# A change to a kernel

A Trainium2 kernel in raw Bass. Each change is traced through the code before it is run; then its result is given, and at the end why.

## The kernel

This version passes the check below. Parts that the changes do not touch are left out, as marked.

~~~python
import concourse.bass as bass
from concourse import mybir
from contextlib import ExitStack
def preln_gat_gcn_lstm_kernel(
    nc: bass.Bass,
    x: bass.AP,
    adj: bass.AP,
    adj_t: bass.AP,
    w_gat: bass.AP,
    w_gat_t: bass.AP,
    a_gat: bass.AP,
    w_gcn0: bass.AP,
# ... lines 13 to 20 left out
):
# ... lines 22 to 24 left out
    ACT = mybir.ActivationFunctionType
    B, N, D = x.shape
    P = 128
    assert D == P and N == 2 * P
    TILES = B * N // P
    PAIRS = B // 2
    NODES = B * N
    QUARTER = TILES // 4
    PN = 2 * N
    EPS = 1e-5
# ... lines 35 to 40 stand in the diff
    out_v = out.rearrange("b (u p) f -> p (b u) f", p=P)
    ctx = ExitStack()
    with ctx:
        def sb(name, shape, dt=fp32):
            return ctx.enter_context(nc.sbuf_tensor(name, shape, dt))
# ... lines 46 to 59 stand in the diff
        wext = sb("wext", [P, D + 1])
        wa2 = sb("wa2", [P, P])
        wt = sb("wt", [P, D])
        a12 = sb("a12", [P, 2])
# ... lines 64 to 97 stand in the diff
        psT = ps[:, 0, :]
        psW = ps[:, 1:3, 0:2 * (D + 1)]
        psS = ps[:, 3, :]
        psPT = ps[:, 4:6, :]
        psA = ps[:, 6:8, 0:2 * (D + 2)]
        x_in = [sem(f"x_in{c}") for c in range(4)]
        gat_w_in = sem("gat_w_in")
        adj_in = sem("adj_in")
        gcn_w_in = sem("gcn_w_in")
# ... lines 107 to 114 stand in the diff
        stats_ok = sem("stats_ok")
        ln_ok = sem("ln_ok")
        dve_step = sem("dve_step")
        a_y = sem("a_y")
        a_T = sem("a_T")
        a_hT = sem("a_hT")
        a_W = sem("a_W")
        a_S = sem("a_S")
        a_wh = sem("a_wh")
        a_t = sem("a_t")
        a_bias = sem("a_bias")
# ... lines 126 to 157 stand in the diff
                body(0)
# ... lines 159 to 170 stand in the diff
                    eng.wait_ge(s, n)
            else:
                eng.wait_ge(s, n)
        LSTM = [(1, 2), (2, 4), (3, 4), (4, 8)]
        def lstm_shape(p, nb):
            return N // p, nb * (N // p), B // (2 * nb)
        def gates_of(p):
            return GATES * p - 1
        gate_base, act_base, h_base = {}, {}, {}
        g0 = a0 = h0 = 0
# ... lines 181 to 186 left out
        h_total = h0
# ... lines 188 to 203 left out
        def _(sp):
# ... lines 205 to 210 left out
            with sp.Fori(0, PAIRS) as q:
                sp.wait_ge(d_out, q + 1)
                sp.dma_start(out_v[:, bass.ds(q * 4, 4), :], xs[:, bass.ds(q * 4, 4), :]).then_inc(stored, 16)
            sp.wait_ge(stored, 16 * PAIRS)
        @block.gpsimd
        def _(pool):
            n = 0
            def done(ins):
                nonlocal n
# ... lines 220 to 328 stand in the diff
                                    after(act, c_h[par], h_n, 0)
                                nc.scalar.activation(lw[:, par, g, 0:cols], ps[:, 4 * par + g, 0:cols],
# ... lines 331 to 339 stand in the diff
            n = 0
            def done(ins):
                nonlocal n
# ... lines 343 to 415 stand in the diff
                    nc.vector.reciprocal(rinv[:, :].rearrange("p (b u) -> p b u", b=2),
# ... lines 417 to 448 stand in the diff
                        ins = nc.vector.scalar_tensor_tensor(dst, ps[:, s, :], 0.0, hi.bitcast(fp32), ALU.max,
# ... lines 450 to 461 stand in the diff
                def one(it):
                    s_n = 0
                    for k in range(p):
                        for par in range(2):
                            a_n = it * (gates_of(p) + p) + (act_base[p] + (0 if k == 0 else 4 + 5 * (k - 1)))
                            row = lambda r: lw[:, par, r, 0:cols]
                            def own(ins):
                                nonlocal s_n
                                s_n += 1
                                ins.then_inc(dve_step, 1)
                                dve.wait_ge(dve_step, it * per + (steps + s_n))
                            dve.wait_ge(c_act[par], a_n + 2)
                            if k == 0:
                                nc.vector.tensor_tensor(row(R_C), row(I), row(G), ALU.mult).then_inc(c_cell[par], 1)
                                dve.wait_ge(c_act[par], a_n + 4)
                            else:
                                own(nc.vector.tensor_tensor(row(R_IG), row(I), row(G), ALU.mult))
                                dve.wait_ge(c_act[par], a_n + 3)
                                own(nc.vector.tensor_tensor(row(R_C), row(F), row(R_C), ALU.mult))
                                nc.vector.tensor_tensor(row(R_C), row(R_C), row(R_IG), ALU.add
                                                        ).then_inc(c_cell[par], 1)
                                dve.wait_ge(c_act[par], a_n + 5)
                            own(nc.vector.tensor_tensor(row(R_H), row(O), row(R_TC), ALU.mult))
                            if k == p - 1:
                                hi = window_cols(h_hi, p, nb, it * 2 + par, k)
                                lo = window_cols(h_lo, p, nb, it * 2 + par, k)
                                src = like_cols(lw[:, par, R_H, :], p, nb)
                            else:
                                hi, lo = s_hi[:, par, 0:cols], s_lo[:, par, 0:cols]
                                src = row(R_H)
                            own(nc.vector.tensor_copy(hi, src))
                            nc.vector.tensor_tensor(lo, src, hi.bitcast(fp32), ALU.subtract).then_inc(c_h[par], 1)
# ... lines 494 to 587 stand in the diff
                            for u in range(2):
                                c = slice((2 * b + u) * P, (2 * b + u + 1) * P)
# ... lines 590 to 600 stand in the diff
                nw, cols, its = lstm_shape(p, nb)
                def one(it):
                    for k in range(p):
                        for par in range(2):
                            chunk = it * 2 + par
                            gates = [I, G, O] if k == 0 else [I, G, F, O]
                            if k == 0 and par == 0 and idx > 0:
                                pp, pnb = LSTM[idx - 1]
# ... lines 609 to 615 stand in the diff
                            for g in gates:
                                ins = product(dst(g), w(0, g), v, True, k == 0)
                                if k == 0:
                                    ins.then_inc(c_gate[par], 1)
                            if k > 0:
                                pe.wait_ge(c_h[par], it * p + (h_base[p] + k))
                                hv = (s_hi[:, par, 0:cols], s_lo[:, par, 0:cols])
                                for g in gates:
# ... lines 624 to 637 stand in the diff
    import concourse.bacc as bacc
    from concourse import mybir
    from concourse.bass_utils import run_bass_kernel_spmd
    x, adj, W = np.asarray(x), np.asarray(adj), np.asarray(L0_gnn_W)
    weight = lambda w: np.ascontiguousarray(np.asarray(w).transpose(2, 0, 1))
    bias = lambda b: np.ascontiguousarray(np.asarray(b).reshape(4, 4, 128).transpose(2, 0, 1))
    ins = {
        "x": x, "adj": adj, "adj_t": np.ascontiguousarray(adj.T), "w_gat": W, "w_gat_t": np.ascontiguousarray(W.T),
        "a_gat": np.ascontiguousarray(np.asarray(L0_gnn_a).reshape(2, 128).T), "w_gcn0": np.asarray(L1_gnn_Wg0), "b_gcn0": np.asarray(L1_gnn_bg0),
        "w_gcn1": np.asarray(L1_gnn_Wg1), "b_gcn1": np.asarray(L1_gnn_bg1), "w_ih_t": weight(L1_gnn_Wih),
# ... lines 648 to 658 left out
~~~

## The check

Each version is built for the chip and then run in the instruction-level simulator with its race detector on. The run must end, and the outputs must be finite and agree with the reference within bounds. A version can fail by a data race, a semaphore race, a deadlock, NaN or inf, wrong values, a read of memory that it has not written, or a refusal by the build. The simulator fills memory that was never written with NaN and refuses most reads of bytes that still belong to an earlier tile. The race detector takes semaphore waits and drains, with what follows from them, as order. Queue order serves between TensorE's matmuls and transposes, except in the row-tile case below; on another engine it does not order a compute instruction's write after an earlier compute instruction's read, whatever the distance. It also counts as data races, when nothing orders them, two engines on one PSUM bank and 32-partition quadrant, reads included; two matmuls from different row tiles of one tiling mode into one bank and quadrant; and two Pool instructions in which different Q7 cores both read or both write the same 16 partitions, the cores being counted from each operand's start partition. A wait on an engine's compute instruction covers its earlier compute instructions. Most reads of SBUF or PSUM bytes last written under another tensor's name are refused, padding included.

## Change 1, to the kernel above

~~~diff
--- before.py
+++ after.py
@@ -35,6 +35,7 @@
     SLOPE = 0.2
     MASKED = -1e30
     SKIPS = 4
+    GCN_LOADS = 10
     GATES = 4
     I, F, G, O = range(GATES)
     x_v = x.rearrange("b (u p) f -> p (b u) f", p=P)
@@ -46,14 +47,14 @@
         def sem(name):
             return ctx.enter_context(nc.semaphore(name))
         xs = sb("xs", [P, TILES, D])
-        h_hi = sb("h_hi", [P, NODES], fp32r)
-        h_lo = sb("h_lo", [P, NODES], fp32r)
         wl_hi = sb("wl_hi", [P, 2, SKIPS, GATES * D], fp32r)
         wl_lo = sb("wl_lo", [P, 2, SKIPS, GATES * D], fp32r)
         work = sb("work", [P, 8192])
         s_hi = sb("s_hi", [P, 4, 512], fp32r)
         s_lo = sb("s_lo", [P, 4, 512], fp32r)
-        wh = sb("wh", [P, 2, 4, D + 2])
+        v_norm = sb("v_norm", [P, 4, D])
+        adj_raw = sb("adj_raw", [P, 2, N])
+        adjT_raw = sb("adjT_raw", [P, 2, N])
         adj_neg = sb("adj_neg", [P, 2, N])
         adjT_hi = sb("adjT_hi", [P, 2, N], fp32r)
         adjT_lo = sb("adjT_lo", [P, 2, N], fp32r)
@@ -64,34 +65,43 @@
         wg_raw = sb("wg_raw", [P, 2, D])
         wg_hi = sb("wg_hi", [P, 2, D], fp32r)
         wg_lo = sb("wg_lo", [P, 2, D], fp32r)
-        brow = sb("brow", [64, 2, 512], fp32r)
-        ones64 = sb("ones64", [64, P], fp32r)
+        b_raw = sb("b_raw", [96, 2, D])
+        b_full = sb("b_full", [96, 2, D])
+        b0_parts = sb("b0_parts", [96, D], fp32r)
+        b1_parts = sb("b1_parts", [64, 4, D], fp32r)
+        rs_full = sb("rs_full", [P, N])
+        rs_parts = sb("rs_parts", [96, N], fp32r)
+        ones = sb("ones", [P, P], fp32r)
         ident = sb("ident", [P, P])
+        ident_r = sb("ident_r", [P, P], fp32r)
         bl_raw = sb("bl_raw", [P, 2, SKIPS * GATES])
         bl = sb("bl", [P, SKIPS * GATES])
         stats = sb("stats", [P, 2, TILES, 6])
-        mean = sb("mean", [P, 2, TILES])
-        rstd = sb("rstd", [P, 2, TILES])
+        shift = sb("shift", [P, 2, TILES])
+        scale = sb("scale", [P, 2, TILES])
         ln_a = sb("ln_a", [P, TILES])
         ln_b = sb("ln_b", [P, TILES])
         ln_c = sb("ln_c", [P, TILES])
         half = sb("half", [P, TILES])
-        m2 = sb("m2", [P, 2, 4])
+        m2 = sb("m2", [P, 3, 4])
         vtop = sb("vtop", [P, 4])
         vneg = sb("vneg", [P, 4])
         negm = sb("negm", [P, 4])
-        ebias = sb("ebias", [P, 2, 4, 2])
-        e_low = sb("e_low", [P, 4, N])
+        ebias = sb("ebias", [P, 3, 4, 2])
         rinv = sb("rinv", [P, 4])
+        with ExitStack() as early:
+            def sb_early(name, shape):
+                return early.enter_context(nc.sbuf_tensor(name, shape, fp32))
+            hT = sb_early("hT", [P, 512])
+            score = sb_early("score", [P, 3, 4, N])
+            e_one = sb_early("e_one", [P, 4, N])
+            e_low = sb_early("e_low", [P, 4, N])
+            prob = sb_early("prob", [P, 4, N])
+            pT = sb_early("pT", [P, 4, N])
+            wh = sb_early("wh", [P, 3, 4, D + 2])
+        h_hi = sb("h_hi", [P, NODES], fp32r)
+        h_lo = sb("h_lo", [P, NODES], fp32r)
         wraw = work[:, 0:4096].rearrange("p (w s g) -> p w s g", w=2, s=SKIPS)
-        tt = work[:, 4096:6144].rearrange("p (q k j) -> p q k j", q=2, k=4)
-        pT = work[:, 6144:7168].rearrange("p (k i) -> p k i", k=4)
-        yn = work[:, 7168:7680].rearrange("p (k f) -> p k f", k=4)
-        hT = work[:, 7680:8192]
-        braw = work[0:64, 4096:5120].rearrange("p (l n) -> p l n", l=2)
-        bhi = work[0:64, 5120:6144].rearrange("p (l n) -> p l n", l=2)
-        araw = work[:, 6144:6656].rearrange("p (u n) -> p u n", u=2)
-        araw2 = work[:, 6656:7168].rearrange("p (u n) -> p u n", u=2)
         lw = work[:, :].rearrange("p (q r n) -> p q r n", q=2, r=8)
         R_C, R_TC, R_IG, R_H = 4, 5, 6, 7
         ps = ctx.enter_context(nc.psum_tensor("ps", [P, 8, 512], fp32))
@@ -107,8 +117,12 @@
         lstm_w_in = sem("lstm_w_in")
         ident_ok = sem("ident_ok")
         pool_step = sem("pool_step")
-        braw_zero = sem("braw_zero")
-        consts_ok = sem("consts_ok")
+        b_zero = sem("b_zero")
+        ones_ok = sem("ones_ok")
+        rs_ps = sem("rs_ps")
+        rs_ok = sem("rs_ok")
+        adjT_ok = sem("adjT_ok")
+        b_ok = sem("b_ok")
         wa_ps = sem("wa_ps")
         wa_ok = sem("wa_ok")
         wl_ok = sem("wl_ok")
@@ -126,32 +140,30 @@
         a_exp = sem("a_exp")
         a_P = sem("a_P")
         a_PT = sem("a_PT")
-        a_pTa = sem("a_pTa")
-        a_pTd = sem("a_pTd")
+        a_pT = sem("a_pT")
         a_att = sem("a_att")
         a_x1 = sem("a_x1")
-        b_y = sem("b_y")
-        b_mm = [sem(f"b_mm{s}") for s in range(5)]
+        b_v = sem("b_v")
+        b_mm = [None] + [sem(f"b_mm{s}") for s in range(1, 5)]
         b_hi = [sem(f"b_hi{s}") for s in range(5)]
         b_lo = [sem(f"b_lo{s}") for s in range(5)]
         c_gate = [sem(f"c_gate{q}") for q in range(2)]
         c_act = [sem(f"c_act{q}") for q in range(2)]
         c_cell = [sem(f"c_cell{q}") for q in range(2)]
         c_h = [sem(f"c_h{q}") for q in range(2)]
-        d_h = sem("d_h")
         d_T = sem("d_T")
         d_out = sem("d_out")
         stored = sem("stored")
         def ticks(eng, depth, unroll, body):
             lead = depth + 1 + (PAIRS - depth - 1) % unroll
             for t in range(lead):
-                body(t, t % 2, lambda s, t=t: 0 <= t - s < PAIRS)
+                body(t, t, lambda s, t=t: 0 <= t - s < PAIRS)
             if PAIRS > lead:
                 with eng.Fori(0, (PAIRS - lead) // unroll) as it:
                     for k in range(unroll):
-                        body(it * unroll + (lead + k), (lead + k) % 2, lambda s: True)
+                        body(it * unroll + (lead + k), lead + k, lambda s: True)
             for t in range(PAIRS, PAIRS + depth):
-                body(t, t % 2, lambda s, t=t: 0 <= t - s < PAIRS)
+                body(t, t, lambda s, t=t: 0 <= t - s < PAIRS)
         def lstm_rounds(eng, p, its, body):
             first = 0
             if p == LSTM[0][0]:
@@ -159,12 +171,6 @@
                 first = 1
             with eng.Fori(first, its) as it:
                 body(it)
-        def pairs_two_by_two(eng, body):
-            for par in range(2):
-                body(par, par)
-            with eng.Fori(1, PAIRS // 2) as it:
-                for par in range(2):
-                    body(it * 2 + par, par)
         def after(eng, s, n, least):
             if isinstance(n, int):
                 if n > least:
@@ -220,109 +226,148 @@
                 n += 1
                 ins.then_inc(pool_step, 1)
                 pool.wait_ge(pool_step, n)
+            done(nc.gpsimd.memset(b_raw[:, :, :], 0.0))
+            nc.gpsimd.nop().then_inc(b_zero, 1)
             done(nc.gpsimd.memset(ident[:, :], 0.0))
             nc.gpsimd.affine_select(out=ident[:, :], in_=ident[:, :], compare_op=ALU.not_equal, fill=1.0, base=0,
                                     pattern=[[-1, P]], channel_multiplier=1).then_inc(ident_ok, 1)
+            nc.gpsimd.memset(wh[:, :, :, D + 1:D + 2], 1.0)
+            nc.gpsimd.memset(ones[:, :].bitcast(fp32), 1.0).then_inc(ones_ok, 1)
             done(nc.gpsimd.memset(half[:, :], -0.5))
-            def norm_scale(which, lo, cnt, steps, count):
-                st = stats[:, which, lo:lo + cnt, :]
+            def norm_scale(which, c):
+                nonlocal n
+                lo = c * QUARTER
+                st = stats[:, which, lo:lo + QUARTER, :]
                 me, qe, mo, qo = st[:, :, 1], st[:, :, 2], st[:, :, 4], st[:, :, 5]
-                a, b, c = (v[:, 0:cnt] for v in (ln_a, ln_b, ln_c))
-                sub = [
-                    lambda: nc.gpsimd.tensor_tensor(a, me, mo, ALU.add),
-                    lambda: nc.gpsimd.tensor_scalar(mean[:, which, lo:lo + cnt], a, 0.5, 0.0, ALU.mult, ALU.add),
-                    lambda: nc.gpsimd.tensor_tensor(b, me, mo, ALU.subtract),
-                    lambda: nc.gpsimd.tensor_tensor(c, b, b, ALU.mult),
-                    lambda: nc.gpsimd.tensor_scalar(c, c, 0.25, EPS, ALU.mult, ALU.add),
-                    lambda: nc.gpsimd.tensor_tensor(b, qe, qo, ALU.add),
-                    lambda: nc.gpsimd.tensor_scalar(b, b, 1.0 / D, 0.0, ALU.mult, ALU.add),
-                    lambda: nc.gpsimd.tensor_tensor(a, b, c, ALU.add),
-                    lambda: nc.gpsimd.tensor_tensor(rstd[:, which, lo:lo + cnt], a, half[:, 0:cnt], ALU.pow),
-                ]
-                for k, f in enumerate(sub[:-1]):
-                    f().then_inc(pool_step, 1)
-                    pool.wait_ge(pool_step, steps + (k + 1))
-                sub[-1]().then_inc(ln_ok, 1)
-                pool.wait_ge(ln_ok, count)
-                return len(sub) - 1
-            pool.wait_ge(stats_ok, TILES)
-            n += norm_scale(0, 0, TILES, n, 1)
+                a, b, d = (v[:, 0:QUARTER] for v in (ln_a, ln_b, ln_c))
+                sc, sh = scale[:, which, lo:lo + QUARTER], shift[:, which, lo:lo + QUARTER]
+                done(nc.gpsimd.tensor_tensor(b, me, mo, ALU.subtract))
+                done(nc.gpsimd.tensor_tensor(d, b, b, ALU.mult))
+                done(nc.gpsimd.tensor_scalar(d, d, 0.25, EPS, ALU.mult, ALU.add))
+                done(nc.gpsimd.tensor_tensor(b, qe, qo, ALU.add))
+                done(nc.gpsimd.tensor_scalar(b, b, 1.0 / D, 0.0, ALU.mult, ALU.add))
+                done(nc.gpsimd.tensor_tensor(a, b, d, ALU.add))
+                done(nc.gpsimd.tensor_tensor(sc, a, half[:, 0:QUARTER], ALU.pow))
+                done(nc.gpsimd.tensor_tensor(b, me, mo, ALU.add))
+                done(nc.gpsimd.tensor_scalar(b, b, -0.5, 0.0, ALU.mult, ALU.add))
+                nc.gpsimd.tensor_tensor(sh, b, sc, ALU.mult).then_inc(ln_ok, 1)
+                pool.wait_ge(ln_ok, which * 4 + c + 1)
+            for c in range(4):
+                pool.wait_ge(stats_ok, (c + 1) * QUARTER)
+                norm_scale(0, c)
+            pool.wait_ge(adj_in, 32)
+            done(nc.gpsimd.tensor_copy(adjT_hi[:, :, :], adjT_raw[:, :, :]))
+            nc.gpsimd.tensor_tensor(adjT_lo[:, :, :], adjT_raw[:, :, :], adjT_hi[:, :, :].bitcast(fp32),
+                                    ALU.subtract).then_inc(adjT_ok, 1)
+            pool.wait_ge(gcn_w_in, GCN_LOADS * 16)
+            done(nc.gpsimd.tensor_copy(wg_hi[:, :, :], wg_raw[:, :, :]))
+            nc.gpsimd.tensor_tensor(wg_lo[:, :, :], wg_raw[:, :, :], wg_hi[:, :, :].bitcast(fp32), ALU.subtract)
+            nc.gpsimd.tensor_copy(ident_r[:, :], ident[:, :])
+            nc.gpsimd.tensor_tensor(bl[:, :], bl_raw[:, 0], bl_raw[:, 1], ALU.add)
+            done(nc.gpsimd.tensor_copy(b_full[:, :, :].bitcast(fp32r), b_raw[:, :, :]))
+            done(nc.gpsimd.tensor_copy(b0_parts[0:32], b_full[0:32, 0]))
+            done(nc.gpsimd.tensor_tensor(b0_parts[32:64], b_raw[32:64, 0], b_full[32:64, 0], ALU.subtract))
+            done(nc.gpsimd.tensor_copy(b0_parts[64:96], b_full[64:96, 0]))
+            for k in range(4):
+                done(nc.gpsimd.tensor_copy(b1_parts[0:32, k], b_full[0:32, 1]))
+                done(nc.gpsimd.tensor_tensor(b1_parts[32:64, k], b_raw[32:64, 1], b_full[32:64, 1], ALU.subtract))
+            nc.gpsimd.nop().then_inc(b_ok, 1)
             pool.wait_ge(lstm_w_in, 32)
             for w in range(2):
                 done(nc.gpsimd.tensor_copy(wl_hi[:, w], wraw[:, w]))
                 nc.gpsimd.tensor_tensor(wl_lo[:, w], wraw[:, w], wl_hi[:, w].bitcast(fp32),
                                         ALU.subtract).then_inc(wl_ok, 1)
+                pool.wait_ge(wl_ok, w + 1)
             for c in range(4):
                 pool.wait_ge(stats_ok, TILES + (c + 1) * QUARTER)
-                n += norm_scale(1, c * QUARTER, QUARTER, n, c + 2)
+                norm_scale(1, c)
         @block.scalar
         def _(act):
             act.dma_start(wext[:, 0:D], w_gat).then_inc(gat_w_in, 16)
             act.dma_start(wt[:, :], w_gat_t).then_inc(gat_w_in, 16)
             act.dma_start(a12[:, :], a_gat).then_inc(gat_w_in, 16)
-            act.dma_start(araw, adj.rearrange("(u p) n -> p u n", p=P)).then_inc(adj_in, 16)
-            act.dma_start(araw2, adj_t.rearrange("(u p) n -> p u n", p=P)).then_inc(adj_in, 16)
+            act.dma_start(adj_raw[:, :, :], adj.rearrange("(u p) n -> p u n", p=P)).then_inc(adj_in, 16)
+            act.dma_start(adjT_raw[:, :, :], adj_t.rearrange("(u p) n -> p u n", p=P)).then_inc(adj_in, 16)
             act.dma_start(wg_raw[:, 0], w_gcn0).then_inc(gcn_w_in, 16)
             act.dma_start(wg_raw[:, 1], w_gcn1).then_inc(gcn_w_in, 16)
-            act.wait_ge(braw_zero, 1)
-            for l, b in enumerate((b_gcn0, b_gcn1)):
-                for r in (0, 32):
-                    for k in range(4):
-                        act.dma_start(braw[r:r + 1, l, k * D:(k + 1) * D],
-                                      b.rearrange("(o f) -> o f", o=1)).then_inc(gcn_w_in, 16)
             act.dma_start(bl_raw[:, 0], b_ih_t.rearrange("f s g -> f (s g)")).then_inc(gcn_w_in, 16)
             act.dma_start(bl_raw[:, 1], b_hh_t.rearrange("f s g -> f (s g)")).then_inc(gcn_w_in, 16)
-            def phase_a(t, par, live):
-                if live(4):
-                    act.wait_ge(a_PT, t - 3)
-                    after(act, a_att, t - 4, 0)
-                    nc.scalar.activation(pT[:, 0:2, :].rearrange("p k i -> p (k i)"), psPT[:, 0, :],
-                                         ACT.Copy).then_inc(a_pTa, 1)
-                if live(3):
-                    pp = (par + 1) % 2
-                    act.wait_ge(a_t, t - 2)
-                    act.wait_ge(a_bias, t - 2)
-                    after(act, a_P, t - 3, 0)
-                    for k in range(4):
-                        nc.scalar.activation(e_low[:, k], tt[:, pp, k], ACT.Exp, scale=SLOPE,
-                                             bias=ebias[:, pp, k, 1:2])
-                        ins = nc.scalar.activation(tt[:, pp, k], tt[:, pp, k], ACT.Exp,
-                                                   bias=ebias[:, pp, k, 0:1])
-                    ins.then_inc(a_exp, 1)
+            act.wait_ge(b_zero, 1)
+            for l, b in enumerate((b_gcn0, b_gcn1)):
+                for r in (0, 32, 64):
+                    act.dma_start(b_raw[r:r + 1, l, :], b.rearrange("(o f) -> o f", o=1)).then_inc(gcn_w_in, 16)
+            def normalise(which, q, s_v):
+                for k in range(4):
+                    i = q * 4 + k
+                    ins = nc.scalar.activation(v_norm[:, k, :],
+                                               xs[:, bass.ds(i, 1), :].rearrange("p o f -> p (o f)"), ACT.Relu,
+                                               scale=scale[:, which, bass.ds(i, 1)],
+                                               bias=shift[:, which, bass.ds(i, 1)])
+                ins.then_inc(s_v, 1)
+            def phase_a(t, ph, live):
                 if live(1):
                     act.wait_ge(a_T, t)
                     after(act, a_S, t - 1, 0)
-                    nc.scalar.activation(hT, psT, ACT.Relu).then_inc(a_hT, 1)
+                    nc.scalar.activation(hT[:, :], psT, ACT.Copy).then_inc(a_hT, 1)
+                if live(0):
+                    if isinstance(t, int):
+                        act.wait_ge(ln_ok, t * 4 // QUARTER + 1 if t < 6 else 4)
+                    after(act, a_T, t, 0)
+                    normalise(0, t, a_y)
                 if live(2):
-                    act.wait_ge(a_W, t - 1)
+                    m = (ph - 2) % 3
+                    act.wait_ge(a_bias, t - 1)
+                    after(act, a_P, t - 2, 0)
+                    for k in range(4):
+                        nc.scalar.activation(e_low[:, k], score[:, m, k], ACT.Exp, scale=SLOPE,
+                                             bias=ebias[:, m, k, 1:2])
+                        ins = nc.scalar.activation(e_one[:, k], score[:, m, k], ACT.Exp,
+                                                   bias=ebias[:, m, k, 0:1])
+                    ins.then_inc(a_exp, 1)
+                if live(1):
+                    act.wait_ge(a_W, t)
                     after(act, a_att, t - 3, 0)
                     nc.scalar.activation(
-                        wh[:, par, :, 0:D + 1].rearrange("p (b u) f -> p b u f", b=2),
+                        wh[:, (ph - 1) % 3, :, 0:D + 1].rearrange("p (b u) f -> p b u f", b=2),
                         psW.rearrange("p b (u f) -> p b u f", u=2), ACT.Copy).then_inc(a_wh, 1)
-            act.wait_ge(consts_ok, 1)
-            ticks(act, 4, 2, phase_a)
-            def phase_b(t, par, live):
-                for s in (4, 3, 2, 1, 0):
-                    if not live(s + 1):
+                if live(3):
+                    act.wait_ge(a_PT, t - 2)
+                    after(act, a_att, t - 3, 0)
+                    for b in range(2):
+                        ins = nc.scalar.activation(pT[:, 2 * b:2 * b + 2, :].rearrange("p k i -> p (k i)"),
+                                                   psPT[:, b, :], ACT.Copy)
+                    ins.then_inc(a_pT, 1)
+            act.wait_ge(ones_ok, 1)
+            ticks(act, 4, 3, phase_a)
+            def phase_b(t, ph, live):
+                for s in (4, 3, 2, 1):
+                    if not live(s):
                         continue
-                    act.wait_ge(b_mm[s], t - s)
+                    act.wait_ge(b_mm[s], t - s + 1)
                     if s == 4:
-                        dst = h_hi[:, bass.ds((t - 5) * PN, PN)]
+                        dst = h_hi[:, bass.ds((t - 4) * PN, PN)]
                     else:
                         dst = s_hi[:, s, :]
-                        after(act, b_mm[s + 1], t - s - 1, 0)
+                        after(act, b_mm[s + 1], t - s, 0)
                     nc.scalar.activation(dst, ps[:, s, :], ACT.Copy if s in (1, 3) else ACT.Relu).then_inc(b_hi[s], 1)
-            ticks(act, 5, 1, phase_b)
+                if live(0):
+                    after(act, b_lo[0], t, 0)
+                    normalise(1, t, b_v)
+            act.wait_ge(ln_ok, 8)
+            ticks(act, 4, 1, phase_b)
             act.wait_ge(wl_ok, 2)
             for p, nb in LSTM:
                 nw, cols, its = lstm_shape(p, nb)
                 def one(it):
+                    def cell_tanh(k, par):
+                        act.wait_ge(c_cell[par], it * p + (h_base[p] + k + 1))
+                        nc.scalar.activation(lw[:, par, R_TC, 0:cols], lw[:, par, R_C, 0:cols],
+                                             ACT.Tanh).then_inc(c_act[par], 1)
                     for k in range(p):
                         for par in range(2):
                             gates = [I, G, O] if k == 0 else [I, G, F, O]
                             g_n = it * gates_of(p) + gate_base[p] + (0 if k == 0 else 3 + 4 * (k - 1))
                             h_n = it * p + h_base[p]
-                            c_n = it * p + (h_base[p] + k + 1)
                             for j, g in enumerate(gates):
                                 act.wait_ge(c_gate[par], g_n + (j + 1))
                                 if k == 0 and j == 0:
@@ -331,9 +376,10 @@
                                                      ACT.Tanh if g == G else ACT.Sigmoid,
                                                      bias=bl[:, (p - 1) * GATES + g:(p - 1) * GATES + g + 1]
                                                      ).then_inc(c_act[par], 1)
-                            act.wait_ge(c_cell[par], c_n)
-                            nc.scalar.activation(lw[:, par, R_TC, 0:cols], lw[:, par, R_C, 0:cols],
-                                                 ACT.Tanh).then_inc(c_act[par], 1)
+                                if k == 0 and par == 1 and j == 0:
+                                    cell_tanh(0, 0)
+                            if k > 0 or par == 1:
+                                cell_tanh(k, par)
                 lstm_rounds(act, p, its, one)
         @block.vector
         def _(dve):
@@ -343,73 +389,53 @@
                 n += 1
                 ins.then_inc(dve_step, 1)
                 dve.wait_ge(dve_step, n)
-            nc.vector.memset(braw, 0.0).then_inc(braw_zero, 1)
-            nc.vector.memset(ones64[:, :].bitcast(fp32), 1.0)
-            nc.vector.memset(wh[:, :, :, D + 1:D + 2], 1.0)
             for c in range(4):
                 dve.wait_ge(x_in[c], 16)
-                with dve.Fori(c * (TILES // 4), (c + 1) * (TILES // 4)) as i:
-                    nc.vector.bn_stats(stats[:, 0, bass.ds(i, 1), :].rearrange("p o s -> p (o s)"),
-                                       xs[:, bass.ds(i, 1), :].rearrange("p o f -> p (o f)")).then_inc(stats_ok, 1)
-            dve.wait_ge(adj_in, 32)
-            nc.vector.tensor_scalar(adj_neg[:, :, :], araw, 0.0, MASKED, ALU.is_equal, ALU.mult)
-            done(nc.vector.tensor_copy(adjT_hi[:, :, :], araw2))
-            nc.vector.tensor_tensor(adjT_lo[:, :, :], araw2, adjT_hi[:, :, :].bitcast(fp32), ALU.subtract)
-            dve.wait_ge(gcn_w_in, 16 * 20)
-            done(nc.vector.tensor_copy(wg_hi[:, :, :], wg_raw[:, :, :]))
-            nc.vector.tensor_tensor(wg_lo[:, :, :], wg_raw[:, :, :], wg_hi[:, :, :].bitcast(fp32), ALU.subtract)
-            nc.vector.tensor_copy(brow[0:32], braw[0:32])
-            done(nc.vector.tensor_copy(bhi[32:64].bitcast(fp32r), braw[32:64]))
-            nc.vector.tensor_tensor(brow[32:64], braw[32:64], bhi[32:64], ALU.subtract)
-            nc.vector.tensor_tensor(bl[:, :], bl_raw[:, 0], bl_raw[:, 1], ALU.add).then_inc(consts_ok, 1)
-            dve.wait_ge(wa_ps, 1)
-            nc.vector.tensor_copy(wext[:, D:D + 1], ps[:, 0, 0:1])
-            nc.vector.tensor_copy(wa2[:, :], ps[:, 0, 1:2].to_broadcast([P, P])).then_inc(wa_ok, 1)
-            dve.wait_ge(consts_ok, 1)
-            def normalise(which, q, s_y, scores=None):
-                for k in range(4):
-                    i = q * 4 + k
-                    if k == 3 and scores is not None:
-                        dve.wait_ge(scores, q - 1)
-                    ins = nc.vector.tensor_scalar(yn[:, k, :],
-                                                  xs[:, bass.ds(i, 1), :].rearrange("p o f -> p (o f)"),
-                                                  mean[:, which, bass.ds(i, 1)], rstd[:, which, bass.ds(i, 1)],
-                                                  ALU.subtract, ALU.mult)
-                ins.then_inc(s_y, 1)
+                with dve.Fori(0, QUARTER // 8) as it:
+                    for k in range(8):
+                        i = it * 8 + (c * QUARTER + k)
+                        nc.vector.bn_stats(stats[:, 0, bass.ds(i, 1), :].rearrange("p o s -> p (o s)"),
+                                           xs[:, bass.ds(i, 1), :].rearrange("p o f -> p (o f)")
+                                           ).then_inc(stats_ok, 1)
+                if c == 0:
+                    dve.wait_ge(wa_ps, 1)
+                    nc.vector.tensor_copy(wext[:, D:D + 1], ps[:, 0, 0:1])
+                    nc.vector.tensor_copy(wa2[:, :], ps[:, 0, 1:2].to_broadcast([P, P])).then_inc(wa_ok, 1)
+                    dve.wait_ge(adj_in, 32)
+                    done(nc.vector.tensor_scalar(adj_neg[:, :, :], adj_raw[:, :, :], 0.0, MASKED, ALU.is_equal,
+                                                 ALU.mult))
             base = n
-            def phase_a(t, par, live):
-                pp = (par + 1) % 2
-                if live(4):
-                    dve.wait_ge(a_PT, t - 3)
-                    after(dve, a_att, t - 4, 0)
-                    nc.vector.tensor_copy(pT[:, 2:4, :].rearrange("p k i -> p (k i)"),
-                                          psPT[:, 1, :]).then_inc(a_pTd, 1)
-                if live(3):
-                    a1 = wh[:, pp, :, D]
-                    dve.wait_ge(a_wh, t - 2)
-                    dve.wait_ge(a_t, t - 2)
-                    nc.vector.tensor_tensor(vtop[:, :], m2[:, pp, :], a1, ALU.add).then_inc(dve_step, 1)
-                    dve.wait_ge(dve_step, (t - 3) * 3 + (base + 1))
+            def phase_a(t, ph, live):
+                def statistics(k):
+                    if live(5):
+                        if k == 0:
+                            dve.wait_ge(a_x1, (t - 5) * 2 + 2)
+                        i = (t - 5) * 4 + k
+                        nc.vector.bn_stats(stats[:, 1, bass.ds(i, 1), :].rearrange("p o s -> p (o s)"),
+                                           xs[:, bass.ds(i, 1), :].rearrange("p o f -> p (o f)")
+                                           ).then_inc(stats_ok, 1)
+                if live(2):
+                    m = (ph - 2) % 3
+                    a1 = wh[:, m, :, D]
+                    dve.wait_ge(a_wh, t - 1)
+                    dve.wait_ge(a_t, t - 1)
+                    nc.vector.tensor_tensor(vtop[:, :], m2[:, m, :], a1, ALU.add).then_inc(dve_step, 1)
+                    statistics(0)
+                    dve.wait_ge(dve_step, (t - 2) * 3 + (base + 1))
                     nc.vector.tensor_scalar(vneg[:, :], vtop[:, :], -SLOPE, None, ALU.mult).then_inc(dve_step, 1)
-                    dve.wait_ge(dve_step, (t - 3) * 3 + (base + 2))
+                    statistics(1)
+                    dve.wait_ge(dve_step, (t - 2) * 3 + (base + 2))
                     nc.vector.scalar_tensor_tensor(negm[:, :], vtop[:, :], -1.0, vneg[:, :], ALU.mult,
                                                    ALU.min).then_inc(dve_step, 1)
-                    dve.wait_ge(dve_step, (t - 3) * 3 + (base + 3))
-                    nc.vector.tensor_tensor(ebias[:, pp, :, 0], a1, negm[:, :], ALU.add)
-                    nc.vector.scalar_tensor_tensor(ebias[:, pp, :, 1], a1, SLOPE, negm[:, :], ALU.mult,
+                    statistics(2)
+                    dve.wait_ge(dve_step, (t - 2) * 3 + (base + 3))
+                    nc.vector.tensor_tensor(ebias[:, m, :, 0], a1, negm[:, :], ALU.add)
+                    nc.vector.scalar_tensor_tensor(ebias[:, m, :, 1], a1, SLOPE, negm[:, :], ALU.mult,
                                                    ALU.add).then_inc(a_bias, 1)
-                if live(0):
-                    after(dve, a_T, t, 0)
-                    normalise(0, t, a_y, a_S if live(2) else None)
-                if live(2):
-                    if not live(0):
-                        dve.wait_ge(a_S, t - 1)
+                    statistics(3)
+                else:
                     for k in range(4):
-                        b, u = k // 2, k % 2
-                        ins = nc.vector.tensor_tensor_reduce(
-                            out=tt[:, par, k], in0=psS[:, b * N:(b + 1) * N], in1=adj_neg[:, u, :], scale=1.0,
-                            scalar=-3e38, op0=ALU.add, op1=ALU.max, accum_out=m2[:, par, k:k + 1])
-                    ins.then_inc(a_t, 1)
+                        statistics(k)
                 if live(4):
                     dve.wait_ge(a_att, t - 3)
                     pa = psA.rearrange("p b (u f) -> p b u f", u=2)
@@ -417,32 +443,40 @@
                                          pa[:, :, :, D + 1]).then_inc(a_x1, 1)
                     dve.wait_ge(a_x1, (t - 4) * 2 + 1)
                     for k in range(4):
+                        if k == 3 and live(1):
+                            dve.wait_ge(a_S, t)
                         xt = xs[:, bass.ds((t - 4) * 4 + k, 1), :].rearrange("p o f -> p (o f)")
                         ins = nc.vector.scalar_tensor_tensor(xt, pa[:, k // 2, k % 2, 0:D], rinv[:, k:k + 1], xt,
                                                              ALU.mult, ALU.add)
                     ins.then_inc(a_x1, 1)
-                if live(3):
-                    dve.wait_ge(a_exp, t - 2)
-                    nc.vector.tensor_tensor(tt[:, pp], tt[:, pp], e_low[:, :, :], ALU.max).then_inc(a_P, 1)
-                if live(4):
-                    dve.wait_ge(a_x1, (t - 4) * 2 + 2)
+                if live(1):
+                    if not live(4):
+                        dve.wait_ge(a_S, t)
+                    m = (ph - 1) % 3
                     for k in range(4):
-                        nc.vector.bn_stats(stats[:, 1, bass.ds((t - 4) * 4 + k, 1), :].rearrange("p o s -> p (o s)"),
-                                           xs[:, bass.ds((t - 4) * 4 + k, 1), :].rearrange("p o f -> p (o f)")
-                                           ).then_inc(stats_ok, 1)
-            dve.wait_ge(ln_ok, 1)
-            ticks(dve, 4, 2, phase_a)
-            def phase_b(t, par, live):
-                for s in (4, 3, 2, 1, 0):
-                    if not live(s + 1):
+                        b, u = k // 2, k % 2
+                        ins = nc.vector.tensor_tensor_reduce(
+                            out=score[:, m, k], in0=psS[:, b * N:(b + 1) * N], in1=adj_neg[:, u, :], scale=1.0,
+                            scalar=-3e38, op0=ALU.add, op1=ALU.max, accum_out=m2[:, m, k:k + 1])
+                    ins.then_inc(a_t, 1)
+                if live(2):
+                    dve.wait_ge(a_exp, t - 1)
+                    after(dve, a_PT, t - 2, 0)
+                    nc.vector.tensor_tensor(prob[:, :, :], e_one[:, :, :], e_low[:, :, :],
+                                            ALU.max).then_inc(a_P, 1)
+            ticks(dve, 5, 3, phase_a)
+            n += 3 * PAIRS
+            def phase_b(t, ph, live):
+                for s in (4, 3, 2, 1):
+                    if not live(s):
                         continue
-                    dve.wait_ge(b_hi[s], t - s)
+                    dve.wait_ge(b_hi[s], t - s + 1)
                     if s == 4:
-                        hi = h_hi[:, bass.ds((t - 5) * PN, PN)]
-                        dst = h_lo[:, bass.ds((t - 5) * PN, PN)]
+                        hi = h_hi[:, bass.ds((t - 4) * PN, PN)]
+                        dst = h_lo[:, bass.ds((t - 4) * PN, PN)]
                     else:
                         hi, dst = s_hi[:, s, :], s_lo[:, s, :]
-                        after(dve, b_mm[s + 1], t - s - 1, 0)
+                        after(dve, b_mm[s + 1], t - s, 0)
                     if s in (1, 3):
                         ins = nc.vector.tensor_tensor(dst, ps[:, s, :], hi.bitcast(fp32), ALU.subtract)
                     else:
@@ -450,12 +484,21 @@
                                                              ALU.subtract)
                     ins.then_inc(b_lo[s], 1)
                 if live(0):
-                    after(dve, b_mm[0], t, 0)
-                    normalise(1, t, b_y)
-            dve.wait_ge(a_T, PAIRS)
-            dve.wait_ge(ln_ok, 5)
-            ticks(dve, 5, 1, phase_b)
-            steps = n + 3 * PAIRS
+                    v = v_norm[:, :, :].rearrange("p k f -> p (k f)")
+                    dve.wait_ge(b_v, t + 1)
+                    after(dve, b_mm[1], t, 0)
+                    nc.vector.tensor_copy(s_hi[:, 0, :], v).then_inc(b_hi[0], 1)
+                    dve.wait_ge(b_hi[0], t + 1)
+                    nc.vector.tensor_tensor(s_lo[:, 0, :], v, s_hi[:, 0, :].bitcast(fp32),
+                                            ALU.subtract).then_inc(b_lo[0], 1)
+            dve.wait_ge(rs_ps, 1)
+            dve.wait_ge(a_x1, 2 * PAIRS)
+            done(nc.vector.tensor_copy(rs_full[:, :].bitcast(fp32r), ps[:, 5, 0:N]))
+            nc.vector.tensor_copy(rs_parts[0:64], rs_full[0:64])
+            nc.vector.tensor_tensor(rs_parts[64:96], ps[64:96, 5, 0:N], rs_full[64:96], ALU.subtract
+                                    ).then_inc(rs_ok, 1)
+            ticks(dve, 4, 1, phase_b)
+            steps = n
             for p, nb in LSTM:
                 nw, cols, its = lstm_shape(p, nb)
                 per = sum(2 * ((1 if k == 0 else 3) - 1 + 2) for k in range(p))
@@ -494,94 +537,79 @@
                     assert s_n == per
                 lstm_rounds(dve, p, its, one)
                 steps += its * per
-            dve.wait_ge(c_h[0], h_total)
-            dve.wait_ge(c_h[1], h_total)
-            def join(q, par):
-                after(dve, d_T, q - 1, 0)
-                nc.vector.tensor_tensor(lw[:, par, 0, :], h_hi[:, bass.ds(q * PN, PN)].bitcast(fp32),
-                                        h_lo[:, bass.ds(q * PN, PN)].bitcast(fp32), ALU.add).then_inc(d_h, 1)
-            def finish(q, par):
-                dve.wait_ge(d_T, q + 1)
-                xq = xs[:, bass.ds(q * 4, 4), :].rearrange("p k f -> p (k f)")
-                nc.vector.tensor_tensor(xq, ps[:, par, :], xq, ALU.add).then_inc(d_out, 1)
-            join(0, 0)
-            join(1, 1)
-            finish(0, 0)
-            with dve.Fori(1, PAIRS // 2) as it:
-                for par in range(2):
-                    join(it * 2 + par, par)
-                    finish(it * 2 + (par - 1), 1 - par)
-            finish(PAIRS - 1, 1)
+            with dve.Fori(0, PAIRS // 4) as it:
+                for par in range(4):
+                    q = it * 4 + par
+                    dve.wait_ge(d_T, q + 1)
+                    xq = xs[:, bass.ds(q * 4, 4), :].rearrange("p k f -> p (k f)")
+                    nc.vector.tensor_tensor(xq, ps[:, par, :], xq, ALU.add).then_inc(d_out, 1)
         @block.tensor
         def _(pe):
             pe.wait_ge(gat_w_in, 48)
             nc.tensor.matmul(ps[:, 0, 0:2], wt[:, :], a12[:, :], start=True, stop=True).then_inc(wa_ps, 1)
             pe.wait_ge(ident_ok, 1)
             pe.wait_ge(wa_ok, 1)
-            def phase_a(t, par, live):
+            def phase_a(t, ph, live):
                 if live(4):
-                    pe.wait_ge(a_P, t - 3)
-                    after(pe, a_pTa, t - 4, 0)
-                    after(pe, a_pTd, t - 4, 0)
-                    for k in range(4):
-                        b, ui = k // 2, k % 2
-                        for uj in range(2):
-                            ins = nc.tensor.transpose(psPT[:, b, uj * N + ui * P:uj * N + (ui + 1) * P],
-                                                      tt[:, par, k, uj * P:(uj + 1) * P], ident[:, :])
-                    ins.then_inc(a_PT, 1)
-                if live(1):
-                    pe.wait_ge(a_y, t)
-                    after(pe, a_hT, t - 1, 0)
-                    for k in range(4):
-                        ins = nc.tensor.transpose(psT[:, k * P:(k + 1) * P], yn[:, k, :], ident[:, :])
-                    ins.then_inc(a_T, 1)
-                if live(2):
-                    pe.wait_ge(a_hT, t - 1)
-                    after(pe, a_wh, t - 2, 0)
-                    for k in range(4):
-                        ins = nc.tensor.matmul(psW[:, k // 2, (k % 2) * (D + 1):(k % 2 + 1) * (D + 1)],
-                                               hT[:, k * P:(k + 1) * P], wext[:, :], start=True, stop=True)
-                    ins.then_inc(a_W, 1)
-                    after(pe, a_t, t - 2, 0)
-                    nc.tensor.matmul(psS, wa2[:, :], hT, start=True, stop=True).then_inc(a_S, 1)
-                if live(4):
-                    pe.wait_ge(a_pTa, t - 3)
-                    pe.wait_ge(a_pTd, t - 3)
+                    pe.wait_ge(a_pT, t - 3)
                     after(pe, a_x1, (t - 4) * 2, 0)
                     for b in range(2):
                         for ui in range(2):
                             for uj in range(2):
                                 ins = nc.tensor.matmul(psA[:, b, ui * (D + 2):(ui + 1) * (D + 2)],
                                                        pT[:, 2 * b + uj, ui * P:(ui + 1) * P],
-                                                       wh[:, par, 2 * b + uj, :],
+                                                       wh[:, (ph - 4) % 3, 2 * b + uj, :],
                                                        start=(uj == 0), stop=(uj == 1))
                     ins.then_inc(a_att, 1)
-            ticks(pe, 4, 2, phase_a)
+                if live(1):
+                    pe.wait_ge(a_hT, t)
+                    after(pe, a_wh, t - 1, 0)
+                    for k in range(4):
+                        ins = nc.tensor.matmul(psW[:, k // 2, (k % 2) * (D + 1):(k % 2 + 1) * (D + 1)],
+                                               hT[:, k * P:(k + 1) * P], wext[:, :], start=True, stop=True)
+                    ins.then_inc(a_W, 1)
+                    after(pe, a_t, t - 1, 0)
+                    nc.tensor.matmul(psS, wa2[:, :], hT[:, :], start=True, stop=True).then_inc(a_S, 1)
+                if live(3):
+                    pe.wait_ge(a_P, t - 2)
+                    after(pe, a_pT, t - 3, 0)
+                    for k in range(4):
+                        b, ui = k // 2, k % 2
+                        for uj in range(2):
+                            ins = nc.tensor.transpose(psPT[:, b, uj * N + ui * P:uj * N + (ui + 1) * P],
+                                                      prob[:, k, uj * P:(uj + 1) * P], ident[:, :])
+                    ins.then_inc(a_PT, 1)
+                if live(0):
+                    pe.wait_ge(a_y, t + 1)
+                    after(pe, a_hT, t, 0)
+                    for k in range(4):
+                        ins = nc.tensor.transpose(psT[:, k * P:(k + 1) * P], v_norm[:, k, :], ident[:, :])
+                    ins.then_inc(a_T, 1)
+            ticks(pe, 4, 3, phase_a)
             def product(dst, w, v, start, stop):
                 for n_, (a, b) in enumerate(((w[0], v[0]), (w[1], v[0]), (w[0], v[1]))):
                     ins = nc.tensor.matmul(dst, a, b, start=start and n_ == 0, stop=stop and n_ == 2)
                 return ins
             def parts(s):
                 return s_hi[:, s, :], s_lo[:, s, :]
-            def phase_b(t, par, live):
-                for s in (4, 3, 2, 1, 0):
-                    if not live(s + 1):
+            def phase_b(t, ph, live):
+                for s in (4, 3, 2, 1):
+                    if not live(s):
                         continue
-                    after(pe, b_lo[s], t - s - 1, 0)
-                    if s == 0:
-                        pe.wait_ge(b_y, t)
-                        for k in range(4):
-                            ins = nc.tensor.transpose(ps[:, 0, k * P:(k + 1) * P], yn[:, k, :], ident[:, :])
-                        ins.then_inc(b_mm[0], 1)
-                        continue
-                    pe.wait_ge(b_lo[s - 1], t - s)
+                    after(pe, b_lo[s], t - s, 0)
+                    pe.wait_ge(b_lo[s - 1], t - s + 1)
                     hi, lo = parts(s - 1)
-                    if s in (1, 3):
-                        l = s // 2
-                        nc.tensor.matmul(ps[:, s, :], ones64[:, :], brow[:, l, :], start=True, stop=False)
+                    if s == 2:
+                        product(ps[:, s, :], (wg_hi[:, 0, :], wg_lo[:, 0, :]), (hi, lo), True, False)
+                        for b in range(2):
+                            ins = nc.tensor.matmul(ps[:, s, b * N:(b + 1) * N], b0_parts[:, :], rs_parts[:, :],
+                                                   start=False, stop=(b == 1))
+                    elif s == 3:
+                        nc.tensor.matmul(ps[:, s, :], ones[0:64, :], b1_parts[:, :, :].rearrange("p k f -> p (k f)"),
+                                         start=True, stop=False)
                         for k in range(4):
                             c = slice(k * P, (k + 1) * P)
-                            ins = product(ps[:, s, c], (hi[:, c], lo[:, c]), (wg_hi[:, l, :], wg_lo[:, l, :]),
+                            ins = product(ps[:, s, c], (hi[:, c], lo[:, c]), (wg_hi[:, 1, :], wg_lo[:, 1, :]),
                                           False, k == 3)
                     else:
                         for b in range(2):
@@ -590,11 +618,16 @@
                                 ins = product(ps[:, s, b * N:(b + 1) * N], (hi[:, c], lo[:, c]),
                                               (adjT_hi[:, u, :], adjT_lo[:, u, :]), u == 0, u == 1)
                     ins.then_inc(b_mm[s], 1)
-            pe.wait_ge(consts_ok, 1)
-            pe.wait_ge(a_x1, 2 * PAIRS)
-            pe.wait_ge(a_hT, PAIRS)
-            ticks(pe, 5, 1, phase_b)
-            for s in range(5):
+            pe.wait_ge(adjT_ok, 1)
+            pe.wait_ge(a_pT, PAIRS)
+            for j in range(4):
+                u, part = j % 2, (adjT_hi, adjT_lo)[j // 2]
+                ins = nc.tensor.matmul(ps[:, 5, 0:N], ones[:, :], part[:, u, :], start=(j == 0), stop=(j == 3))
+            ins.then_inc(rs_ps, 1)
+            pe.wait_ge(b_ok, 1)
+            pe.wait_ge(rs_ok, 1)
+            ticks(pe, 4, 1, phase_b)
+            for s in range(1, 5):
                 pe.wait_ge(b_lo[s], PAIRS)
             pe.wait_ge(wl_ok, 2)
             for idx, (p, nb) in enumerate(LSTM):
@@ -609,7 +642,7 @@
                                 for q in range(2):
                                     pe.wait_ge(c_h[q], it * (pp * nb // pnb) + (h_base[pp] + pp * nb // pnb))
                             a_n = it * (gates_of(p) + p) + act_base[p] + (0 if k == 0 else 5 * k - 2)
-                            after(pe, c_act[par], a_n, 0)
+                            after(pe, c_act[par], a_n - (1 if k == 0 else 0), 0)
                             w = lambda m, g: (wl_hi[:, m, p - 1, g * D:(g + 1) * D], wl_lo[:, m, p - 1, g * D:(g + 1) * D])
                             v = (window_cols(h_hi, p, nb, chunk, k), window_cols(h_lo, p, nb, chunk, k))
                             dst = lambda g: like_cols(ps[:, 4 * par + g, :], p, nb)
@@ -624,14 +657,16 @@
                                     product(ps[:, 4 * par + g, 0:cols], w(1, g), hv, False, True
                                             ).then_inc(c_gate[par], 1)
                 lstm_rounds(pe, p, its, one)
-            def turn(q, par):
-                pe.wait_ge(d_h, q + 1)
-                after(pe, d_out, q - 1, 0)
+            pe.wait_ge(c_h[0], h_total)
+            pe.wait_ge(c_h[1], h_total)
+            for q in range(PAIRS):
+                after(pe, d_out, q - 3, 0)
                 for k in range(4):
-                    ins = nc.tensor.transpose(ps[:, par, k * P:(k + 1) * P], lw[:, par, 0, k * P:(k + 1) * P],
-                                              ident[:, :])
+                    c = slice((4 * q + k) * P, (4 * q + k + 1) * P)
+                    dst = ps[:, q % 4, k * P:(k + 1) * P]
+                    nc.tensor.matmul(dst, h_hi[:, c], ident_r[:, :], start=True, stop=False)
+                    ins = nc.tensor.matmul(dst, h_lo[:, c], ident_r[:, :], start=False, stop=True)
                 ins.then_inc(d_T, 1)
-            pairs_two_by_two(pe, turn)
 def kernel(x, adj, L0_gnn_W, L0_gnn_a, L1_gnn_Wg0, L1_gnn_bg0, L1_gnn_Wg1, L1_gnn_bg1, L1_gnn_Wih, L1_gnn_Whh,
            L1_gnn_bih, L1_gnn_bhh):
     import numpy as np
~~~

### Trace

1. The diff, hunk by hunk.
 - `GCN_LOADS = 10` is new.
 - h_hi and h_lo move behind an `early` stack holding hT, score, e_one, e_low, prob, pT and wh. New names: v_norm, adj_raw, adjT_raw, b_*, rs_*, ones, ident_r, shift, scale. m2 and ebias get three slots.
 - Semaphores: b_zero, ones_ok, rs_*, adjT_ok, b_ok, a_pT, b_v.
 - `ticks` passes the real phase; `pairs_two_by_two` goes.
 - Pool takes constants and a quarter-wise norm. ACT takes normalise and a moved `cell_tanh`. DVE is reordered, with depth 5.
 - PE: reordered phase A, row sum in bank 5, GCN as (A v)W + rs·b, `a_n - 1`, and a final transpose by two matmuls in banks 0-3.

2. Space. B is not printed. 64 would overflow even the passing code, and the `t < 6` test suits PAIRS=16, so B=32. xs, h_hi, h_lo and work take 4×32768=131072; wl 32768; s_hi/s_lo 16384: 180224. v_norm and five adj tensors add 12288: 192512. wext, wa2, wt and a12 add 1548: 194060. wg adds 3072: 197132. b_* add 4608, rs_* 2048, ones and identities 1536: 205324. bl 192, stats 3072, shift/scale 1024, ln/half 1024: 210636. Small ones add 208: 210844. The Trainium skill's SBUF page leaves about 208 KiB, 212992 bytes. About 2,000 spare bytes absorb the padding of a few small tensors.

3. The early tensors take 2048+12288+4×4096+6240=36960 bytes, inside the 65536 of h_hi/h_lo. Does a phase-B write to h hit live early data? The first h_hi write waits for b_mm[4]; PE came through `pe.wait_ge(rs_ok, 1)`, which follows every DVE phase-A instruction and its waits on a_exp, a_wh and a_att. PE's own reads precede b_mm. All accessors are therefore ordered. Phase B writes all 16 pairs under the h names before the LSTM reads them.

4. Pool. `done(memset(b_raw))` precedes the b_zero nop, so that nop cannot signal early. Loads are 2 wg + 2 bl + 6 bias = 10. Could slices starting at partitions 32 and 64 race, since cores count from the start partition? Every offset slice and its neighbour sit in `done(...)`, including b_full before them and the last b1_parts before the b_ok nop. wg_lo, ident_r and bl are covered by the wait on b_full. No memory is shared unordered.

5. norm_scale: ln_ok ends at 4 and then 8. Scale is (var+eps)^-0.5, and shift is -(me+mo)/2·scale. Each reuse of b follows a `done`. Relu(scale·x+shift) equals the old normalise plus Relu; phase A then copies psT.

6. Ticks. ACT/PE: lead=5+11%3=7, three trips for t=7..15, tail 16..19. DVE: lead=6+10%3=7, tail 16..20. Ph 7, 8, 9 keep t mod 3 in the loop. ACT ln_ok waits are 1 for t=0..3, 2 for t=4,5 and 4 for t=6, ahead of the loop without such waits.

7. Phase A progress at tick t. PE att(t-4) needs a_pT and a_x1 from tick t-1. ACT hT(t-1) needs T and S from tick t-1. PE W/S(t-1) needs that hT plus old a_wh and a_t. PT(t-3) needs a_P from tick t-1. T(t) needs ACT normalise(t), whose wait is a_T≥t. DVE bias(t-2) needs tick t-1 results, then ACT exp, then DVE prob. wh waits for W and att(t-4), both issued earlier by PE. At t=0, t=7 and t=19 no cycle appears.

8. Phase A reuse. score[(t-1)%3] last held pair t-4, and DVE waited for its exp through a_exp≥t-2. wh of pair t-4 is freed by a_att≥t-3. e_one/e_low wait for a_P≥t-2, prob for a_PT≥t-2, pT for a_att. Is negm rewritten while DVE's own ebias reads are open? The a_exp wait in the previous tick follows ACT's a_bias wait, closing it. rinv closes through att(t-4), which waited for a_x1≥2(t-4). PE reads wh with only an a_pT wait, but ACT's wh copy precedes that instruction, so it is covered.

9. PSUM in phase A. Bank 0 waits for a_hT, 1-2 for a_wh, 3 for a_t, 4-5 for a_pT, 6-7 for a_x1. The row sum goes to bank 5 after a_pT≥16, and DVE reads it after rs_ps. PE does not touch the bank until rs_ok.

10. dve_step: n=1 after adj_neg, so base=1. Three increments per pair give 49, matching `n += 3 * PAIRS`. The rs_full `done` waits for 50 and steps starts at 50.

11. GCN algebra. Stage 1: lhsT v[j,f], rhs adjT[j,i] gives (Av)^T. Stage 2 applies W0 and adds b⊗rowsum: rows 0, 32 and 64 give b_hi·rs_hi, b_lo·rs_hi and b_hi·rs_lo. Other b rows are zero and the rs rows finite. A(vW+1b)=AvW+rs·b holds. Stage 3 returns nodes to partitions with b1, and stage 4 applies A. Bias matmuls use start=False after the full-bank product, so they add. Stage 1's second start in one bank clears bits only after the first half is complete.

12. Phase B counts, at t=5, s=1: PE needs b_lo[0]≥5 from DVE tick 4; ACT needs b_mm[1]≥5 and b_mm[2]≥4. Normalise waits for b_lo[0]≥5, and DVE's s_hi[0] write for b_mm[1]≥5. Descending s makes each available. The first normalise is ordered behind phase A's transposes by ACT's a_T≥16 wait. The last t=19 touches only s=4.

13. LSTM. Is `a_n - 1` too small? At k=0 the previous act in that par is tanh on SBUF; one less still includes the O gate, the last PSUM read. Moving tanh(par 0) behind par 1's first gate needs c_gate[1], which PE gives without that tanh, and c_h[1], finished by DVE in the previous round. Per-par c_act order stays I,G,O,tanh. s_hi and h reuse still hangs on gates read by ACT and on c_h.

14. Output. PE waits for both h_total. h_hi and h_lo accumulate against ident_r (ready by b_ok) and yield h transposed. q=4 waits for d_out≥1, freeing bank 0. DVE waits for d_T≥q+1, so the removed c_h waits are implied. All four trips of four pairs cover 16.

15. Weighing. No fault was found. The riskiest access is the h write over the early tensors, closed by `pe.wait_ge(rs_ok, 1)` with the b_mm chain. Residual risk is the tight SBUF total and use of handles after their stack closes, on which the printed lines show no refusal. The forecast is a pass.

Verdict before the run: it passes the check (chance of passing: 84 in 100).

### Result

The version passed the check.

## Why change 1 passed

A near version failed with a data race:

~~~text
RaceCondition: Single-core race (core 0)
READ(shift) without proper synchronization with prior op WRITE(shift) which is Pool instruction #41, but this READ is only synchronized with Pool instructions through #31.
Prior Instruction I-157 :  PL TensorTensor wait:S[pool_step]>=30 out=[dt.float32@shift_set+32:[[128, 128], [1, 16]]] in=[dt.float32@ln_b_set:[[64, 128], [1, 16]], dt.float32@scale_set+32:[[128, 128], [1, 16]]] op=AluOpType.mult  update:S[ln_ok]++1
[cut]
~~~

From that version to this one:

~~~diff
--- before.py
+++ after.py
@@ -312,5 +312,5 @@
                 if live(0):
                     if isinstance(t, int):
-                        act.wait_ge(ln_ok, t * 4 // QUARTER + 1)
+                        act.wait_ge(ln_ok, t * 4 // QUARTER + 1 if t < 6 else 4)
                     after(act, a_T, t, 0)
                     normalise(0, t, a_y)
@@ -466,4 +466,5 @@
                                             ALU.max).then_inc(a_P, 1)
             ticks(dve, 5, 3, phase_a)
+            n += 3 * PAIRS
             def phase_b(t, ph, live):
                 for s in (4, 3, 2, 1):
@@ -498,5 +499,5 @@
                                     ).then_inc(rs_ok, 1)
             ticks(dve, 4, 1, phase_b)
-            steps = n + 3 * PAIRS
+            steps = n
             for p, nb in LSTM:
                 nw, cols, its = lstm_shape(p, nb)
~~~

The easiest place to break is `normalise(0, t, a_y)` on ScalarE, which reads `scale` and `shift` while Pool still produces them by quarters. With QUARTER = 16 and four tiles per pair, a quarter serves four pairs. ACT's static trips are t=0..6, and the loop for t=7..15 has no `ln_ok` wait. The last static trip must therefore cover all four quarters: `act.wait_ge(ln_ok, t * 4 // QUARTER + 1 if t < 6 else 4)`.

The near version waited at t=6 for 6·4//16+1 = 2. From pair 8 (tile 32) on, nothing ordered the loop's reads. The message fits: the unordered write is at `shift_set+32`, the third quarter, Pool #41, with ACT synchronised only through #31, ten Pool instructions earlier. Only `normalise` reads `shift`, and phase B's call follows `act.wait_ge(ln_ok, 8)`, so the reader is phase A's `normalise`. The rule comes from the check and the message: a cross-engine read needs a wait that covers the write.

`n += 3 * PAIRS` closes a second gap. Without it n goes from 1 to 2 at the `rs_full` copy, so `done` waits for 2 when `dve_step` already holds 49, and `rs_parts` reads `rs_full` unordered. The VectorE page says same-engine queue order does not make such a read safe. That failure was not run. `steps` is 50 in both versions.

On a chip. No chip run of this version is shown, and a pass in the simulator leaves that open.

The trace in hindsight. The forecast was right. Step 6 decided it: seven static trips, waits of 1, 2 and 4, then "the loop without such waits". It did not say that pairs 8 to 15 depend on that 4, and step 15 called the h write over the early tensors riskiest instead. Step 10 closed the other near fault: base 1, 49 after phase A, the `rs_full` wait at 50. Recounted: SBUF 210844 of about 212,800 bytes, early tensors 36960, loads 10, ACT and DVE lead 7. One sentence of step 11 is too broad: only stage 2's bias matmuls use `start=False` after the full-bank product. Stage 3's bias matmul comes first with `start=True`, and its products then add with `start=False`, which gives the same sum. B=32 in step 2 rested on a guess; the message's 16-element quarter confirms it. The pass settles step 15's doubts about the SBUF total and about handles used after their stack closes, for the build and simulator.

To carry over. When one full wait becomes chunked waits and the consumer has static trips before a dynamic loop without that wait, check that the last static trip waits for every chunk the loop reads. Also check that a Python step counter includes increments issued inside the loops before its next wait.
